# Selective scan block: the handling of the transposed-u (`u_T`) group in the final unit of the last batch, on the tensor and scalar engines

A Trainium2 kernel in raw Bass, reviewed for correctness before it was run.

## The reference

~~~python
import numpy as np
import jax
import jax.numpy as jnp
def _softmax(x, axis=-1):
    return jax.nn.softmax(x, axis=axis)
def _gelu(x):
    return jax.nn.gelu(x, approximate=True)
def _silu(x):
    return jax.nn.silu(x)
def _sigmoid(x):
    return jax.nn.sigmoid(x)
def _layernorm(x, axis=-1, eps=1e-05):
    m = jnp.mean(x, axis=axis, keepdims=True)
    v = jnp.var(x, axis=axis, keepdims=True)
    return (x - m) / jnp.sqrt(v + eps)
def _scatter_add(tgt, idx, src, axis=0):
    return tgt.at[idx].add(src)
def _segment_sum(src, seg, n):
    return jax.ops.segment_sum(src, seg, n)
kernel_name = 'mk_prb_d1_jaxref_r4_49d362'
def setup_inputs(seed: int=0):
    np.random.seed(seed)
    _w = jnp.asarray
    def _L0_attn_setup():
        import jax, jax.numpy as jnp
        import numpy as np
        from functools import partial
        H = 512
        DI = 1024
        N = 16
        K = 4
        R = 128
        B = 2
        L = 256
        def _silu(v):
            return v * jax.nn.sigmoid(v)
        def _mamba_fwd(x, Win, Wconv, bconv, Wx, Wdt, bdt, Wout, A_log, D):
            sg = jax.lax.stop_gradient
            proj = jnp.einsum('blh,eh->bel', x, Win)
            hs, gate = (proj[:, :DI], proj[:, DI:])
            hs = jax.lax.conv_general_dilated(hs, Wconv, window_strides=(1,), padding=[(K - 1, 0)], dimension_numbers=('NCH', 'OIH', 'NCH'), feature_group_count=DI)
            hs = _silu(hs + bconv[None, :, None])
            ssm_p = jnp.einsum('bdl,pd->blp', hs, Wx)
            dt_in, Bm, Cm = (ssm_p[..., :R], ssm_p[..., R:R + N], ssm_p[..., R + N:])
            dt = jax.nn.softplus(jnp.einsum('blr,dr->bld', dt_in, Wdt) + bdt)
            dt = jnp.transpose(dt, (0, 2, 1))
            A = -jnp.exp(A_log)
            dA = jnp.exp(A[None, :, None, :] * dt[:, :, :, None])
            dBu = sg(dt[:, :, :, None] * Bm[:, None, :, :]) * hs[:, :, :, None]
            dA = sg(dA)
            Cm = sg(Cm)
            xs = (jnp.transpose(dA, (2, 0, 1, 3)), jnp.transpose(dBu, (2, 0, 1, 3)), jnp.transpose(Cm, (1, 0, 2)))
            h0 = jnp.zeros((x.shape[0], DI, N), jnp.float32)
            def step(h, inp):
                dA_t, dBu_t, C_t = inp
                h = dA_t * h + dBu_t
                y = jnp.einsum('bdn,bn->bd', h, C_t)
                return (h, y)
            _, ys = jax.lax.scan(step, h0, xs)
            y = jnp.transpose(ys, (1, 2, 0))
            y = y + hs * D[None, :, None]
            y = y * _silu(gate)
            y = y / 2.0 + sg(y / 2.0)
            return jnp.einsum('bdl,hd->blh', y, Wout)
        key = jax.random.key(seed)
        ks = jax.random.split(key, 10)
        s = 0.02
        return {'x': jax.random.normal(ks[0], (B, L, H), jnp.float32), 'Win': jax.random.normal(ks[1], (2 * DI, H), jnp.float32) * s, 'Wconv': jax.random.normal(ks[2], (DI, 1, K), jnp.float32) * 0.2, 'bconv': jax.random.normal(ks[3], (DI,), jnp.float32) * 0.1, 'Wx': jax.random.normal(ks[4], (R + 2 * N, DI), jnp.float32) * s, 'Wdt': jax.random.normal(ks[5], (DI, R), jnp.float32) * s, 'bdt': jax.random.normal(ks[6], (DI,), jnp.float32) * 0.1, 'Wout': jax.random.normal(ks[7], (H, DI), jnp.float32) * s, 'A_log': jnp.log(jnp.broadcast_to(jnp.arange(1, N + 1, dtype=jnp.float32), (DI, N))), 'D': jnp.ones((DI,), jnp.float32)}
    _L0_attn_in = _L0_attn_setup()
    def _L0_ffn_setup():
        import jax, jax.numpy as jnp
        import numpy as np
        BF16 = jnp.bfloat16
        E4M3 = jnp.float8_e4m3fn
        FEATURES = 512
        HIDDEN = 2048
        B, S = (4, 512)
        def _qdot(x, w, out_dtype=BF16):
            return jnp.dot(x.astype(E4M3), w.astype(E4M3), preferred_element_type=out_dtype)
        key = jax.random.key(seed)
        k1, k2, k3 = jax.random.split(key, 3)
        x = jax.random.normal(k1, (B, S, FEATURES), dtype=BF16)
        w_gating = jax.random.normal(k2, (2, FEATURES, HIDDEN), dtype=jnp.float32) / np.sqrt(FEATURES)
        w_linear = jax.random.normal(k3, (HIDDEN, FEATURES), dtype=jnp.float32) / np.sqrt(HIDDEN)
        return {'x': x, 'w_gating': w_gating, 'w_linear': w_linear}
    _L0_ffn_in = _L0_ffn_setup()
    _d = {'L0_attn_x': _L0_attn_in['x'], 'L0_attn_Win': _L0_attn_in['Win'], 'L0_attn_Wconv': _L0_attn_in['Wconv'], 'L0_attn_bconv': _L0_attn_in['bconv'], 'L0_attn_Wx': _L0_attn_in['Wx'], 'L0_attn_Wdt': _L0_attn_in['Wdt'], 'L0_attn_bdt': _L0_attn_in['bdt'], 'L0_attn_Wout': _L0_attn_in['Wout'], 'L0_attn_A_log': _L0_attn_in['A_log'], 'L0_attn_D': _L0_attn_in['D'], 'L0_ffn_w_gating': _L0_ffn_in['w_gating'], 'L0_ffn_w_linear': _L0_ffn_in['w_linear']}
    _x0 = _d['L0_attn_x']
    _d['L0_attn_x'] = jax.random.normal(jax.random.fold_in(jax.random.key(seed), 1), (4, 512, 512), dtype=_x0.dtype)
    del _x0
    return _d
def reference(L0_attn_x, L0_attn_Win, L0_attn_Wconv, L0_attn_bconv, L0_attn_Wx, L0_attn_Wdt, L0_attn_bdt, L0_attn_Wout, L0_attn_A_log, L0_attn_D, L0_ffn_w_gating, L0_ffn_w_linear):
    def _L0_attn_ref(x, Win, Wconv, bconv, Wx, Wdt, bdt, Wout, A_log, D):
        import jax, jax.numpy as jnp
        import numpy as np
        from functools import partial
        H = 512
        DI = 1024
        N = 16
        K = 4
        R = 128
        B = 2
        L = 256
        def _silu(v):
            return v * jax.nn.sigmoid(v)
        def _mamba_fwd(x, Win, Wconv, bconv, Wx, Wdt, bdt, Wout, A_log, D):
            sg = jax.lax.stop_gradient
            proj = jnp.einsum('blh,eh->bel', x, Win)
            hs, gate = (proj[:, :DI], proj[:, DI:])
            hs = jax.lax.conv_general_dilated(hs, Wconv, window_strides=(1,), padding=[(K - 1, 0)], dimension_numbers=('NCH', 'OIH', 'NCH'), feature_group_count=DI)
            hs = _silu(hs + bconv[None, :, None])
            ssm_p = jnp.einsum('bdl,pd->blp', hs, Wx)
            dt_in, Bm, Cm = (ssm_p[..., :R], ssm_p[..., R:R + N], ssm_p[..., R + N:])
            dt = jax.nn.softplus(jnp.einsum('blr,dr->bld', dt_in, Wdt) + bdt)
            dt = jnp.transpose(dt, (0, 2, 1))
            A = -jnp.exp(A_log)
            dA = jnp.exp(A[None, :, None, :] * dt[:, :, :, None])
            dBu = sg(dt[:, :, :, None] * Bm[:, None, :, :]) * hs[:, :, :, None]
            dA = sg(dA)
            Cm = sg(Cm)
            xs = (jnp.transpose(dA, (2, 0, 1, 3)), jnp.transpose(dBu, (2, 0, 1, 3)), jnp.transpose(Cm, (1, 0, 2)))
            h0 = jnp.zeros((x.shape[0], DI, N), jnp.float32)
            def step(h, inp):
                dA_t, dBu_t, C_t = inp
                h = dA_t * h + dBu_t
                y = jnp.einsum('bdn,bn->bd', h, C_t)
                return (h, y)
            _, ys = jax.lax.scan(step, h0, xs)
            y = jnp.transpose(ys, (1, 2, 0))
            y = y + hs * D[None, :, None]
            y = y * _silu(gate)
            y = y / 2.0 + sg(y / 2.0)
            return jnp.einsum('bdl,hd->blh', y, Wout)
        return _mamba_fwd(x, Win, Wconv, bconv, Wx, Wdt, bdt, Wout, A_log, D)
    def _L0_ffn_ref(x, w_gating, w_linear):
        import jax, jax.numpy as jnp
        import numpy as np
        BF16 = jnp.bfloat16
        E4M3 = jnp.float8_e4m3fn
        FEATURES = 512
        HIDDEN = 2048
        B, S = (4, 512)
        def _qdot(x, w, out_dtype=BF16):
            return jnp.dot(x.astype(E4M3), w.astype(E4M3), preferred_element_type=out_dtype)
        ff_gate = _qdot(x, w_gating[0])
        gate_value = jax.nn.gelu(ff_gate)
        ff1 = _qdot(x, w_gating[1])
        activations = gate_value * ff1
        outputs = _qdot(activations, w_linear)
        return outputs
    x = L0_attn_x
    xn = _layernorm(x, axis=-1)
    x = x + _L0_attn_ref(xn, L0_attn_Win, L0_attn_Wconv, L0_attn_bconv, L0_attn_Wx, L0_attn_Wdt, L0_attn_bdt, L0_attn_Wout, L0_attn_A_log, L0_attn_D) + _L0_ffn_ref(xn, L0_ffn_w_gating, L0_ffn_w_linear)
    return x
_drawn_inputs = setup_inputs
def setup_inputs(seed=0):
    import zlib
    import numpy as np
    out = dict(_drawn_inputs(seed))
    spreads = {'L0_attn_D': (1.0, 0.2)}
    factors = {}
    for name, (base, spread) in spreads.items():
        noise = np.random.default_rng([zlib.crc32(name.encode()), seed]).standard_normal(out[name].shape)
        drawn = base * np.exp(spread * noise) if base else spread * noise
        out[name] = jnp.asarray(drawn.astype(out[name].dtype))
    for name, factor in factors.items():
        out[name] = (out[name] * factor).astype(out[name].dtype)
    return out
~~~

## The kernel before

This version deadlocked:

~~~text
DeadlockException: Deadlock detected!
simulate(): machine quiescent with 6 timeline(s) still parked — deadlock:
  core 0 I-10767: parked on SemWait { wait: SyncWait { sync_type: semaphore, id: 199, ant_name: Some("u_T_ready"), wait_mode: sem_ge_imm, wait_value: Some(33), wait_reg: None }, receive_overhead_ns: 12 }
  core 0 I-10871: parked on SemWait { wait: SyncWait { sync_type: semaphore, id: 96, ant_name: Some("barrier_Pool_Activation_PE_DVE_SP_gather"), wait_mode: sem_ge_imm, wait_value: Some(4), wait_reg: None }, receive_overhead_ns: 8 }
  core 0 I-2489: parked on SemWait { wait: SyncWait { sync_type: semaphore, id: 217, ant_name: Some("out_b_added"), wait_mode: sem_ge_imm, wait_value: Some(17), wait_reg: None }, receive_overhead_ns: 0 }
  core 0 I-4297: parked on SemWait { wait: SyncWait { sync_type: semaphore, id: 205, ant_name: Some("gate_mm"), wait_mode: sem_ge_imm, wait_value: Some(32), wait_reg: None }, receive_overhead_ns: 4 }
  core 0 I-7549: parked on SemWait { wait: SyncWait { sync_type: semaphore, id: 201, ant_name: Some("dbu_mm"), wait_mode: sem_ge_imm, wait_value: Some(155), wait_reg: None }, receive_overhead_ns: 7 }
  core 0 I-7551: parked on DeviceAcquire { device: Engine { engine: DVE, component: WAIT_STAGE }, role: OTHER, parts: DeviceParts { mask: 65535, mode: 0 } }
  The program has branches, so an instruction said to be still to come may never run.
[cut]
~~~

Parts that the change does not touch are left out, as marked.

~~~python
from contextlib import ExitStack
import concourse.bass as bass
from concourse import mybir
F32 = mybir.dt.float32
F32R = mybir.dt.float32r
BF16 = mybir.dt.bfloat16
FP8 = mybir.dt.float8e4
U8 = mybir.dt.uint8
ALU = mybir.AluOpType
ACT = mybir.ActivationFunctionType
P = 128
B, L, H = 4, 512, 512
DI, N, TAPS, R = 1024, 16, 4, 128
HID = 2048
T = B * L
HT = H // P
LT = L // P
KU = DI // P
EPS = 1e-5
FP8_MAX = 240.0
Z_CAP = 30.0
C_TAP, C_BCONV, C_BDT, C_D, NCOL = 0, 4, 5, 6, 7
CHUNK = 2048
CHUNKS = (2 * H // P * HID + HID // P * H) // CHUNK
CHUNKS_PER_B = CHUNKS // B
NS = 2
G = N // NS
G_AHEAD = G - 2
G_PER_B = G_AHEAD // (B - 1)
SLOTS = 4
WINS = 4
DTS = 4
SWITCH, GATED, GELU = 6, 7, 2
DBUS, PRODS, HPS, DECAYS, SCALED = 5, 4, 6, 2, 2
POOL_LAG, PE_LAG, Z_AHEAD = 3, 4, 2
LIGHT, HEAVY = (0, 2, 3, 5, 7, 8, 10, 12), (0, 1, 3, 4, 6, 7, 9, 10, 12)
POOLED = (LIGHT, HEAVY, HEAVY, HEAVY, HEAVY, HEAVY, LIGHT, LIGHT)
FEW, MANY = (5, 9, 13), (4, 6, 9, 11, 14)
BY_SCALE = (MANY, FEW, FEW, FEW, FEW, (5, 8, 11, 14), MANY, MANY)
# ... lines 40 to 57 left out
OWN, BY_POOL = others(POOLED), others(BY_SCALE)
PROD, HP, DBU, SCALE = Ring(OWN, PRODS), Ring(POOLED, HPS), Ring(BY_POOL, DBUS), Ring(BY_SCALE, SCALED)
DECAY = Ring(BY_SCALE, DECAYS)
ADDED = [{n: [m for m in POOLED[k] if min(m + PE_LAG, N - 1) == n] for n in range(N)} for k in range(KU)]
BANKS = 2
HIDS = (3, 3, 3, 3, 4)
FFN_UNITS, MOST = len(HIDS), max(HIDS)
FFN, FFN_COPIED = (5, 5, 5, 5, 4), (10, 10, 10, 10, 8)
OUT_B, OUT_B_ADDED = (11, -3, -3, -3), (15, 4, 4, 4)
GATE = (12, 11, 11, 11, 12, 12, 12, 10)
U_T, U_T_AFTER = (4, 5, 5, 5, 12, 6, 5, 5), (0, 0, 0, 0, 0, 0, 0, 0)
U_T_COPIED = {(0, 8): 0, (1, 9): 1, (2, 9): 2, (3, 9): 3, (5, 1): 4, (5, 10): 5, (6, 9): 6, (7, 9): 7}
OUT_A_LIN = {4: (), 5: (("out_a", 0, -3), ("lin", 0, 8), ("out_a", 1, 10)),
             6: (("out_a", 2, -3), ("lin", 1, 5), ("lin", 2, 9)), 7: (("out_a", 3, -3), ("lin", 3, 6))}
MADE = {group[:2]: k for k in OUT_A_LIN for group in OUT_A_LIN[k]}
OUT_A_ADDED = {(5, 4): 0, (5, 15): 1, (6, 4): 2, (7, 4): 3}
LIN_COPIED = {(5, 15): 0, (6, 12): 1, (6, 15): 2, (7, 13): 3}
GELU_USED = (4, 4, 4, 4, 4)
BACK = 4
def build(nc, x, xT, win_hs, win_gate, wdt, wx, cols, alog, wffn, wout, outT):
    dram = [nc.dram_tensor(name, shape, dt, kind="Internal").ap() for name, shape, dt in (
        ("xnT_d", [B, P, HT * L], F32), ("xn8_d", [B, P, HT * L], U8), ("unit_d", [B * KU, P, 3 * L], F32),
        ("bc_d", [B, 2 * N, L], F32), ("w8_d", [CHUNKS, P, CHUNK], U8))]
    with ExitStack() as both:
        ident = both.enter_context(nc.sbuf_tensor("ident", [P, P], F32))
        neg_a = both.enter_context(nc.sbuf_tensor("neg_a", [P, KU, N], F32))
        b_head = both.enter_context(nc.sbuf_tensor("b_head", [P, G_AHEAD * NS, L], F32))
        c_head = both.enter_context(nc.sbuf_tensor("c_head", [P, G_AHEAD * NS, L], F32))
        unit = both.enter_context(nc.sbuf_tensor("unit", [P, 2, 3, L], F32))
        bT_all = both.enter_context(nc.sbuf_tensor("bT_all", [P, B, LT, N], F32))
        b_head_loaded = both.enter_context(nc.semaphore("b_head_loaded"))
        c_loaded = [both.enter_context(nc.semaphore(f"c_loaded{g}")) for g in range(G)]
        unit_loaded = [both.enter_context(nc.semaphore(f"unit_loaded{i}")) for i in range(2)]
# ... lines 91 to 93 left out
def block_a(nc, x, win_hs, wx, wdt, cols, alog, wffn, ident, neg_a, ahead, dram):
    xnT_d, xn8_d, unit_d, bc_d, w8_d = dram
    b_head, c_head, unit, bT_all, b_head_loaded, c_loaded, unit_loaded = ahead
    with ExitStack() as ctx:
        def sb(name, shape, dt=F32):
            return ctx.enter_context(nc.sbuf_tensor(name, shape, dt))
        def ps(name, shape):
            return ctx.enter_context(nc.psum_tensor(name, shape, F32))
        def sem(name):
            return ctx.enter_context(nc.semaphore(name))
# ... lines 104 to 168 left out
        def _(sp):
# ... lines 170 to 172 left out
            def load_x(b):
                tiles = x_rest[:, (b - 1) * LT:b * LT, :] if b else xn
                sp.dma_start(tiles, x[b * L:(b + 1) * L, :].rearrange("(t p) h -> p t h", p=P)
                             ).then_inc(x_rest_loaded if b else x_loaded, 16)
            def load_chunk(c):
                sp.dma_start(wf[:, :], row(wffn, c)).then_inc(wf_loaded, 16)
# ... lines 179 to 194 left out
            def body(b, last):
# ... lines 196 to 210 left out
                for k in range(KU):
# ... lines 212 to 215 left out
                    if last and k < G_AHEAD:
                        sp.dma_start(c_head[:, k * NS:(k + 1) * NS, :].rearrange("p n l -> p (n l)"),
                                     bc_d[0:1, N + k * NS:N + (k + 1) * NS, :].rearrange("o n l -> o (n l)").broadcast_to([P, NS * L])
                                     ).then_inc(c_loaded[k], 16)
                    elif last:
                        u = k - G_AHEAD
                        sp.dma_start(unit[:, u, :, :].rearrange("p w l -> p (w l)"), row(unit_d, u)).then_inc(unit_loaded[u], 16)
# ... lines 223 to 264 left out
        def _(dve):
            LN_LINKS, CONV_LINKS = 7, TAPS - 2
# ... lines 267 to 362 left out
        def _(act):
# ... lines 364 to 393 left out
            def body(b, last):
# ... lines 395 to 439 left out
                act.wait_ge(bT_mm, b + 1)
                nc.scalar.activation(bT_all[:, b:b + 1, :, :] if last else bT_all[:, bass.ds(b, 1), :, :],
                                     tp[0][:, 0:LT * 2 * N].rearrange("p (o t n) -> p o t n", o=1, t=LT)[:, :, :, 0:N],
                                     ACT.Copy).then_inc(bT_copied, 1)
            run_batches(act, body)
        @block.tensor
        def _(pe):
# ... lines 447 to 482 left out
            def body(b, last):
# ... lines 484 to 515 left out
                if not last:
                    pe.wait_ge(xnT_ready, b * HT + HT + HT - 1 + 2)
                else:
                    pe.wait_ge(bT_copied, B)
                pe.sem_inc(waited, 1)
# ... lines 521 to 524 left out
def pe_pieces(k):
# ... lines 526 to 532 left out
    if k < HT:
        group(OUT_B[k], "out_b", k)
    else:
        for name, h, first in OUT_A_LIN[k]:
            group(first, name, h)
# ... lines 538 to 550 left out
def block_b(nc, xT, win_gate, wout, outT, ident, neg_a, ahead, dram):
# ... lines 552 to 554 left out
    with ExitStack() as ctx:
        def sb(name, shape, dt=F32):
            return ctx.enter_context(nc.sbuf_tensor(name, shape, dt))
        def ps(name, shape):
            return ctx.enter_context(nc.psum_tensor(name, shape, F32))
        def sem(name):
            return ctx.enter_context(nc.semaphore(name))
# ... lines 562 to 632 left out
        def slot_left(ring, done, b, k, n):
            (k, n), wrapped = ring.before(k, n)
            return done, ring.count(b, k, n) + (0 if wrapped else ring.total)
        def scanned_before(ring, b, k, n):
            (k, n), wrapped = ring.before(k, n)
            return scanned, (b * KU + k - (KU if wrapped else 0)) * N + n + 1
        def unit_loads(b, k):
            return b * (16 * KU // 2) + 16 * (k // 2) + 16
# ... lines 641 to 653 left out
        def _(sp):
# ... lines 655 to 667 left out
                    tile = sum(HIDS[:k]) + j
                    at = (k % 2 * MOST + j) * (CHUNK // 2)
                    sp.dma_start(w8_sb[:, at:at + CHUNK // 2],
                                 w8_d[tile // 2, :, tile % 2 * (CHUNK // 2):(tile % 2 + 1) * (CHUNK // 2)]).then_inc(wffn_loaded[k % 2], 16)
            def load_wlin():
                sp.dma_start(w8_sb[:, :].rearrange("p (c n) -> p c n", c=HID // P * H // CHUNK),
                             w8_d[HID // P // 2:CHUNKS, :, :].rearrange("c p n -> p c n")).then_inc(wlin_loaded, 16)
            def load_xnT(b):
                sp.dma_start(xnT[:, :, :].rearrange("p k l -> p (k l)"), row(xnT_d, b)).then_inc(xnT_loaded, 16)
            def load_xn8(b):
                sp.dma_start(xn8[:, :, :].rearrange("p k l -> p (k l)"), row(xn8_d, b)).then_inc(xn8_loaded, 16)
            def load_acc(b, h):
                sp.dma_start(acc[:, h, :], xT[h * P:(h + 1) * P, bass.ds(b * L, L)]).then_inc(acc_loaded[h], 16)
            def store_out(b, h):
                wait(out_b_added, b * HT + h + 1 + HT)
                sp.dma_start(outT[h * P:(h + 1) * P, bass.ds(b * L, L)], acc[:, h, :]).then_inc(out_stored[h], 16)
            load_xn8(0)
            load_wffn(0)
            load_wgate(0)
            load_xnT(0)
            for g in range(G_AHEAD, G):
                load_states(0, g, b_all, 0, b_loaded)
                load_states(0, g, c_all, N, c_loaded)
            load_wgate(1)
            load_wffn(1)
            sp.dma_start(wout_sb[:, :, :], wout).then_inc(wout_loaded, 16)
            for h in range(HT):
                load_acc(0, h)
            def loads(b, k, opening):
                u = b * KU + k
                last_batch = isinstance(b, int) and not opening
                if not (opening and k == 0) and not (last_batch and k == KU - 1):
                    wait(da_ready, u * N)
                    wait(dbu_ready, DBU.until(b, k))
                    wait(prod_used, PROD.until(b, k) - len(OWN[k - 1]) + 1 + PROD.total)
                    load_unit(u + 1, (k + 1) % 2)
                    wait(gate_mm, u)
                    load_wgate((k + 1) % KU)
                if k < FFN_UNITS - 1 and not (opening and k == 0):
                    wait(ffn_mm, ffn_groups(b, k))
                    load_wffn(k + 1)
                if k == FFN_UNITS:
                    wait(ffn_mm, ffn_groups(b, k))
                    load_wlin()
                    if not last_batch:
                        load_xn8(b + 1)
                if k == KU - 1 and not last_batch:
                    for g in range(G):
                        wait(dbu_ready, DBU.until(b, k, (g + 1) * NS))
                        load_states(b + 1, g, b_all, 0, b_loaded)
                        wait(prod_ready, PROD.until(b, k, (g + 1) * NS))
                        wait(hp_ready, HP.until(b, k, (g + 1) * NS))
                        load_states(b + 1, g, c_all, N, c_loaded)
                        if g == 5:
                            wait(lin_mm, b * HT + HT)
                            load_wffn(0)
                            wait(gate_mm, u + 1)
                            load_xnT(b + 1)
            def outs(b, k):
                store_out(b - 1, k)
                wait(out_stored[k], b * 16)
                load_acc(b, k)
            for k in range(HT):
                loads(0, k, True)
            with sp.Fori(0, B - 1) as b:
                for k in range(HT, KU):
                    loads(b, k, False)
                for k in range(HT):
                    loads(b + 1, k, False)
                    outs(b + 1, k)
            for k in range(HT, KU):
                loads(B - 1, k, False)
            for h in range(HT):
                store_out(B - 1, h)
            for h in range(HT):
                wait(out_stored[h], 16 * B)
        @block.scalar
        def _(act):
            def sum_of(b, k):
                act.wait_ge(hp_used, HP.until(b, k + 1) + HP.total)
                nc.scalar.activation(y_t[:, :], yT[k % 2][:, :], ACT.Copy).then_inc(y_t_ready, 1)
            def scale_u(b, k, n, opening):
                act.wait_ge(u_T_ready, b * KU + k + 1)
                act.wait_ge(bT_ready, b + 1)
                act.wait_ge(*slot_left(SCALE, dbu_mm, b, k, n))
                for t in range(LT):
                    ins = nc.scalar.activation(scaled[:, SCALE.slot(k, n), t * P:(t + 1) * P], u_T[:, k % 2, t * P:(t + 1) * P], ACT.Copy,
                                               scale=bT[:, t, n:n + 1])
                ins.then_inc(scaled_ready, 1)
            def body(b, k, opening):
                u = b * KU + k
                before = (k - 1) % KU
                first = opening and k == 0
                for n in range(N):
                    if n == GELU and 1 <= k <= FFN_UNITS:
                        act.wait_ge(ffn_copied, ffn_groups(b, k))
                        tiles = gate_bf[:, 0:HIDS[k - 1], :]
                        nc.scalar.activation(tiles, tiles, ACT.Gelu_apprx_tanh).then_inc(gelu_ready, 1)
                        nc.scalar.preload_act_table_set("natural_log_exp_and_others")
                    if n == SWITCH and first:
                        nc.scalar.activation(ident_bf[:, :], ident[:, :], ACT.Copy).then_inc(ident_bf_ready, 1)
                    if n == SWITCH and not first:
                        if k == 0:
                            sum_of(b - 1, before)
                        else:
                            sum_of(b, before)
                        act.wait_ge(gate_mm, u)
                        if not (opening and k == 1):
                            act.wait_ge(y2_ready, u - 1)
                        nc.scalar.activation(sg[:, :], mm[plan[(before, "gate", 0)][0]][:, :], ACT.Silu).then_inc(sg_ready, 1)
                        nc.scalar.preload_act_table_set("natural_log_exp_and_others")
                    if n == 0:
                        act.wait_ge(unit_loaded[k % 2], unit_loads(b, k))
                    if n == 1 and first:
                        act.wait_ge(u_T_mm, 1)
                        nc.scalar.activation(u_T[:, 0, :], yT[1][:, :], ACT.Copy).then_inc(u_T_ready, 1)
                    if n == 1 and k == 0:
                        nc.scalar.activation(bT[:, :, :].rearrange("p (o t) n -> p o t n", o=1),
                                             bT_all[:, 0:1, :, :] if opening else bT_all[:, bass.ds(b, 1), :, :],
                                             ACT.Copy).then_inc(bT_ready, 1)
                    if (k, n) in U_T_COPIED and not (isinstance(b, int) and b == B - 1 and U_T_COPIED[k, n] == KU - 1):
                        made = U_T_COPIED[k, n]
                        act.wait_ge(u_T_mm, b * KU + made + 2)
                        nc.scalar.activation(u_T[:, (made + 1) % 2, :], mm[plan[(made, "u_T", 0)][0]][:, :],
                                             ACT.Copy).then_inc(u_T_ready, 1)
                    if n + Z_AHEAD in BY_SCALE[k]:
                        scale_u(b, k, n + Z_AHEAD, opening)
                    target = da[n % SLOTS][:, :]
                    if n in BY_SCALE[k]:
                        target = decay[:, DECAY.slot(k, n), :]
                        if not (opening and DECAY.before(k, n)[1]):
                            act.wait_ge(*scanned_before(DECAY, b, k, n))
                    elif n >= SLOTS:
                        act.wait_ge(*state_left(b, k, n - SLOTS))
                    elif k > 0:
                        act.wait_ge(*state_left(b, k - 1, n - SLOTS + N))
                    elif not opening:
                        act.wait_ge(*state_left(b - 1, KU - 1, n - SLOTS + N))
                    nc.scalar.activation(target, unit[:, k % 2, 0, :], ACT.Exp,
                                         scale=neg_a[:, k, n:n + 1]).then_inc(da_ready, 1)
                    if k < FFN_UNITS and 0 <= n - FFN_COPIED[k] < 2 * HIDS[k]:
                        at = n - FFN_COPIED[k]
                        if at == 0 and not first:
                            act.wait_ge(act8_ready, b * FFN_UNITS + k)
                        act.wait_ge(ffn_mm, ffn_groups(b, k) + at + 1)
                        nc.scalar.activation((gate_bf, up_bf)[at % 2][:, at // 2, :], mm[plan[(k, "ffn", at)][0]][:, :],
                                             ACT.Copy).then_inc(ffn_copied, 1)
                    if (k, n) in LIN_COPIED:
                        h = LIN_COPIED[k, n]
                        act.wait_ge(lin_mm, b * HT + h + 1)
                        act.wait_ge(out_b_mm, b * HT + HT)
                        nc.scalar.activation(ffn_bf[:, h, :], mm[plan[(MADE["lin", h], "lin", h)][0]][:, :], ACT.Copy).then_inc(lin_copied, 1)
            run_units(act, body)
            act.wait_ge(gate_mm, B * KU)
            act.wait_ge(y2_ready, B * KU - 1)
            nc.scalar.activation(sg[:, :], mm[plan[(KU - 1, "gate", 0)][0]][:, :], ACT.Silu).then_inc(sg_ready, 1)
            sum_of(B - 1, KU - 1)
        @block.gpsimd
        def _(pool):
            def body(b, k, opening):
                u = b * KU + k
                for n in range(N):
                    if n == 0:
                        pool.wait_ge(unit_loaded[k % 2], unit_loads(b, k))
                    if n in BY_POOL[k]:
                        if k == 0 and (n % NS == 0 or n - 1 not in BY_POOL[k]):
                            if n >= G_AHEAD * NS:
                                pool.wait_ge(b_loaded[n // NS], b * 16 + 16)
                            elif not opening:
                                pool.wait_ge(b_loaded[n // NS], b * 16)
                            elif n == 0:
                                pool.wait_ge(b_head_loaded, 16 * (B - 1))
                        if not (opening and DBU.before(k, n)[1]):
                            pool.wait_ge(*scanned_before(DBU, b, k, n))
                        nc.gpsimd.tensor_tensor(dbu[:, DBU.slot(k, n), :], unit[:, k % 2, 1, :], b_all[n // NS][:, n % NS, :],
                                                ALU.mult).then_inc(dbu_ready, 1)
                    m = n - POOL_LAG
                    if m in POOLED[k]:
                        tile = hp[:, HP.slot(k, m), :]
                        pool.wait_ge(scanned, u * N + m + 1)
                        if k == 0 and (m % NS == 0 or m - 1 not in POOLED[k]):
                            pool.wait_ge(c_loaded[m // NS], b * 16 + 16)
                        nc.gpsimd.tensor_tensor(tile, tile, c_all[m // NS][:, m % NS, :], ALU.mult).then_inc(hp_ready, 1)
            run_units(pool, body)
        @block.vector
        def _(dve):
            def times_c(b, k, n):
                dve.wait_ge(scanned, (b * KU + k) * N + n + 1)
                dve.wait_ge(*slot_left(PROD, prod_used, b, k, n))
                if k == 0 and (n % NS == 0 or n - 1 not in OWN[k]):
                    dve.wait_ge(c_loaded[n // NS], b * 16 + 16)
                nc.vector.tensor_tensor(prod[:, PROD.slot(k, n), :], da[n % SLOTS][:, :], c_all[n // NS][:, n % NS, :],
                                        ALU.mult).then_inc(prod_ready, 1)
            def gated(u, k):
                dve.wait_ge(back_mm, u + 1)
                dve.wait_ge(sg_ready, u + 1)
                nc.vector.tensor_tensor(y2[:, k, :], yT[k % 2][:, :], sg[:, :], ALU.mult).then_inc(y2_ready, 1)
            def add_first_half(b, h):
                dve.wait_ge(acc_loaded[h], b * 16 + 16)
                dve.wait_ge(out_a_mm, b * HT + h + 1)
                nc.vector.tensor_tensor(acc[:, h, :], mm[plan[(MADE["out_a", h], "out_a", h)][0]][:, :], acc[:, h, :],
                                        ALU.add).then_inc(out_a_added, 1)
            def add_second_half(b, h, bank):
                dve.wait_ge(out_b_mm, b * HT + h + 1 + HT)
                dve.wait_ge(out_a_added, b * HT + h + 1)
                nc.vector.tensor_tensor(acc[:, h, :], bank[:, :], acc[:, h, :], ALU.add).then_inc(out_b_added, 1)
            def body(b, k, opening):
                u = b * KU + k
                first = opening and k == 0
                for n in range(N):
                    dve.wait_ge(da_ready, u * N + n + 1)
                    state = da[n % SLOTS][:, :]
                    given = state, dbu[:, DBU.slot(k, n), :] if n in BY_POOL[k] else None
                    if n in BY_POOL[k]:
                        dve.wait_ge(dbu_ready, DBU.count(b, k, n))
                    else:
                        dve.wait_ge(dbu_mm, SCALE.count(b, k, n) + SCALE.total)
                        given = decay[:, DECAY.slot(k, n), :], state
                    if n in POOLED[k]:
                        dve.wait_ge(*slot_left(HP, hp_used, b, k, n))
                        state = hp[:, HP.slot(k, n), :]
                    nc.vector.tensor_tensor_scan(state, given[0], given[1], 0.0, ALU.mult, ALU.add).then_inc(scanned, 1)
                    if n > 0 and n - 1 in OWN[k]:
                        times_c(b, k, n - 1)
                    elif n == 0 and k > 0:
                        times_c(b, k - 1, N - 1)
                    elif n == 0 and not opening:
                        times_c(b - 1, KU - 1, N - 1)
                    if k < HT and n == OUT_B_ADDED[k] and not opening:
                        add_second_half(b - 1, k, mm[plan[(k, "out_b", k)][0]])
                    if 1 <= k <= FFN_UNITS and n == GELU_USED[k - 1]:
                        tiles = gate_bf[:, 0:HIDS[k - 1], :]
                        dve.wait_ge(gelu_ready, b * FFN_UNITS + k)
                        nc.vector.tensor_tensor(tiles, tiles, up_bf[:, 0:HIDS[k - 1], :], ALU.mult).then_inc(act_bf_ready, 1)
                    if 1 <= k <= FFN_UNITS and n == GELU_USED[k - 1] + 1:
                        dve.wait_ge(act_bf_ready, b * FFN_UNITS + k)
                        dve.sem_inc(waited, 1)
                        nc.vector.tensor_scalar(act8[:, sum(HIDS[:k - 1]):sum(HIDS[:k]), :].bitcast(FP8), gate_bf[:, 0:HIDS[k - 1], :],
                                                FP8_MAX, -FP8_MAX, ALU.min, ALU.max, saturate=False).then_inc(act8_ready, 1)
                    if n == GATED and not first:
                        gated(u - 1, (k - 1) % KU)
                    if (k, n) in OUT_A_ADDED:
                        add_first_half(b, OUT_A_ADDED[k, n])
            run_units(dve, body)
            times_c(B - 1, KU - 1, N - 1)
            gated(B * KU - 1, KU - 1)
            for h in range(HT):
                add_second_half(B - 1, h, last_banks[h])
        @block.tensor
        def _(pe):
            def back(u, k):
                pe.wait_ge(y_t_ready, u + 1)
                for t in range(LT):
                    ins = nc.tensor.transpose(yT[k % 2][:, t * P:(t + 1) * P], y_t[:, t * P:(t + 1) * P], ident[:, :])
                ins.then_inc(back_mm, 1)
            def project_out(bank, h, c, first):
                return nc.tensor.matmul(bank[:, :], wout_sb[:, c, h * P:(h + 1) * P], y2[:, c, :],
                                        start=(c == first), stop=(c == KU // 2 - 1))
            def add_ffn(bank, b, h):
                pe.wait_ge(ident_bf_ready, 1)
                pe.wait_ge(lin_copied, b * HT + h + 1)
                return nc.tensor.matmul(bank[:, :], ident_bf[:, :], ffn_bf[:, h, :], start=False, stop=True)
            def take_bank(b, k, group, opening):
                bank, befores = plan[(k,) + group]
                for i, ((kb, name, at), wrapped) in enumerate(befores):
                    if not (opening and (wrapped or name == "out_b")) and not (i and name == "out_b"):
                        pe.wait_ge(*bank_read(b - 1 if wrapped else b, kb, name, at))
                    if name != "out_b" and not (opening and wrapped):
                        break
                return mm[bank]
            def turn_u(bank, slot):
                for t in range(LT):
                    ins = nc.tensor.transpose(bank[:, t * P:(t + 1) * P], unit[:, slot, 1, t * P:(t + 1) * P], ident[:, :])
                ins.then_inc(u_T_mm, 1)
            def turn_scaled(b, k, n):
                pe.wait_ge(scaled_ready, SCALE.count(b, k, n))
                pe.wait_ge(*state_left(b, k, n - SLOTS))
                for t in range(LT):
                    ins = nc.tensor.transpose(da[n % SLOTS][:, t * P:(t + 1) * P], scaled[:, SCALE.slot(k, n), t * P:(t + 1) * P],
                                              ident[:, :])
                ins.then_inc(dbu_mm, 1)
            group_bank = {}
            def beside(b, k, piece, opening):
                name, h, c = piece
                if name == "out_b" and opening:
                    return
                if name == "u_T":
                    if isinstance(b, int) and b == B - 1 and k == KU - 1:
                        return
                    bank = take_bank(b, k, (name, h), opening)
                    if k < KU - 1:
                        pe.wait_ge(unit_loaded[(k + 1) % 2], unit_loads(b, k + 1))
                    else:
                        pe.wait_ge(unit_loaded[0], unit_loads(b + 1, 0))
                    turn_u(bank, (k + 1) % 2)
                    return
                if name == "ffn":
                    j, s = divmod(h, 2)
                    if h == 0:
                        pe.wait_ge(wffn_loaded[k % 2], wffn_loads(b, k))
                        if k == 0:
                            pe.wait_ge(xn8_loaded, b * 16 + 16)
                    bank = take_bank(b, k, (name, h), opening)
                    pe.sem_inc(waited, 1)
                    for f in range(HT):
                        ins = nc.tensor.matmul(bank[:, :], wffn[:, k % 2, j, f, s, :].bitcast(FP8), xn8[:, f, :].bitcast(FP8),
                                               start=(f == 0), stop=(f == HT - 1))
                    ins.then_inc(ffn_mm, 1)
                    return
                if c == 0:
                    group_bank[name] = take_bank(b, k, (name, h), opening)
                bank = group_bank[name]
                if name == "gate":
                    if c == 0:
                        pe.wait_ge(wgate_loaded[k % 2], unit_loads(b, k))
                        if k == 0:
                            pe.wait_ge(xnT_loaded, b * 16 + 16)
                    ins = nc.tensor.matmul(bank[:, :], wgate[:, k % 2, c * P:(c + 1) * P], xnT[:, c, :],
                                           start=(c == 0), stop=(c == 3))
                    done = gate_mm
                elif name == "lin":
                    if c == 0:
                        pe.wait_ge(wlin_loaded, b * 16 + 16)
                        pe.wait_ge(act8_ready, b * FFN_UNITS + FFN_UNITS)
                        pe.sem_inc(waited, 1)
                    for i in range(4 * c, 4 * c + 4):
                        ins = nc.tensor.matmul(bank[:, :], wlin[:, i, h * P:(h + 1) * P].bitcast(FP8), act8[:, i, :].bitcast(FP8),
                                               start=(i == 0), stop=(i == HID // P - 1))
                    done = lin_mm
                elif name == "out_a":
                    if c == 0:
                        pe.wait_ge(wout_loaded, 16)
                        pe.wait_ge(y2_ready, b * KU + KU // 2)
                    ins = project_out(bank, h, c, 0)
                    done = out_a_mm
                else:
                    if c == 0:
                        pe.wait_ge(y2_ready, b * KU)
                    ins = project_out(bank, h, KU // 2 + c, KU // 2)
                    if c == 3:
                        ins = add_ffn(bank, b - 1, h)
                    done = out_b_mm
                if c == 3:
                    ins.then_inc(done, 1)
            def add_state(k, product, last):
                for t in range(LT):
                    ins = nc.tensor.matmul(yT[k % 2][:, t * P:(t + 1) * P], product[:, t * P:(t + 1) * P], ident[:, :],
                                           start=False, stop=last, is_transpose=True, skip_group_check=True)
                return ins
            def body(b, k, opening):
                u = b * KU + k
                first = opening and k == 0
                before, *after = pe_pieces(k)
                for piece in before:
                    beside(b, k, piece, opening)
                pe.wait_ge(unit_loaded[k % 2], unit_loads(b, k))
                if not (opening and k < 2):
                    pe.wait_ge(y2_ready, u - 1)
                elif k == 1:
                    pe.wait_ge(u_T_ready, 1)
                for t in range(LT):
                    nc.tensor.matmul(yT[k % 2][:, t * P:(t + 1) * P], unit[:, k % 2, 2, t * P:(t + 1) * P], ident[:, :],
                                     start=(t == 0), stop=False, is_transpose=True, skip_group_check=True)
                for n, pieces in enumerate(after):
                    if n in OWN[k]:
                        pe.wait_ge(prod_ready, PROD.count(b, k, n))
                        add_state(k, prod[:, PROD.slot(k, n), :], False).then_inc(prod_used, 1)
                    for m in ADDED[k][n]:
                        pe.wait_ge(hp_ready, HP.count(b, k, m))
                        add_state(k, hp[:, HP.slot(k, m), :], m == POOLED[k][-1]).then_inc(hp_used, 1)
                    if n + SLOTS in BY_SCALE[k]:
                        turn_scaled(b, k, n + SLOTS)
                    if n == BACK and not first:
                        back(u - 1, (k - 1) % KU)
                    for piece in pieces:
                        beside(b, k, piece, opening)
            pe.sem_inc(prod_used, PROD.total)
            pe.sem_inc(hp_used, HP.total)
            pe.sem_inc(dbu_mm, SCALE.total)
            pe.wait_ge(unit_loaded[0], 16)
            turn_u(yT[1], 0)
            pe.sem_inc(out_b_mm, HT)
            pe.sem_inc(out_b_added, HT)
            run_units(pe, body)
            def begin(h):
                for c in range(KU // 2, KU - 1):
                    project_out(last_banks[h], h, c, KU // 2)
            pe.wait_ge(y2_ready, B * KU - 1)
            pe.wait_ge(lin_copied, B * HT)
            pe.wait_ge(sg_ready, B * KU)
            pe.wait_ge(out_a_added, B * HT)
            begin(0)
            begin(1)
            back(B * KU - 1, KU - 1)
            pe.wait_ge(prod_ready, B * PROD.total)
            begin(2)
            begin(3)
            pe.wait_ge(y2_ready, B * KU)
            for h in range(HT):
                project_out(last_banks[h], h, KU - 1, KU // 2)
                add_ffn(last_banks[h], B - 1, h).then_inc(out_b_mm, 1)
def kernel(L0_attn_x, L0_attn_Win, L0_attn_Wconv, L0_attn_bconv, L0_attn_Wx, L0_attn_Wdt, L0_attn_bdt,
           L0_attn_Wout, L0_attn_A_log, L0_attn_D, L0_ffn_w_gating, L0_ffn_w_linear):
    import numpy as np
    import concourse.bacc as bacc
    from concourse.bass_utils import run_bass_kernel_spmd
    x = np.asarray(L0_attn_x).reshape(T, H)
    win = np.asarray(L0_attn_Win).reshape(2, KU, P, HT, P)
    win_hs = win[0].transpose(3, 0, 2, 1).reshape(P, KU, HT * P)
    win_gate = win[1].transpose(0, 3, 2, 1).reshape(KU, P, HT * P)
    wdt = np.asarray(L0_attn_Wdt).T
    wx = np.asarray(L0_attn_Wx).reshape(R + 2 * N, KU, P).transpose(2, 1, 0)
    columns = [np.asarray(L0_attn_Wconv).reshape(DI, TAPS)]
# ... lines 1081 to 1094 left out
    args = [nc.dram_tensor(name, a.shape, mybir.dt.from_np(a.dtype), kind="ExternalInput").ap() for name, a in arrays.items()]
    outT = nc.dram_tensor("out", (H, T), F32, kind="ExternalOutput").ap()
# ... lines 1097 to 1100 left out
~~~

## The change

Every unit of the scan block transposes the next unit's `u` tile on the tensor engine into a shared PSUM bank, and the scalar engine copies it out to `u_T`. In the last unit of the last batch there is no next unit, and the earlier version skipped both the transposes and the copy. The new version runs both there too, on the `unit` slot that is already resident and without waiting for a load that is never issued. The counts of `u_T_mm` and `u_T_ready`, and the bank hand-over planned from them, are then the same in every batch.

~~~diff
--- before.py
+++ after.py
@@ -784,9 +784,9 @@
                     if n == 1 and k == 0:
                         nc.scalar.activation(bT[:, :, :].rearrange("p (o t) n -> p o t n", o=1),
                                              bT_all[:, 0:1, :, :] if opening else bT_all[:, bass.ds(b, 1), :, :],
                                              ACT.Copy).then_inc(bT_ready, 1)
-                    if (k, n) in U_T_COPIED and not (isinstance(b, int) and b == B - 1 and U_T_COPIED[k, n] == KU - 1):
+                    if (k, n) in U_T_COPIED:
                         made = U_T_COPIED[k, n]
                         act.wait_ge(u_T_mm, b * KU + made + 2)
                         nc.scalar.activation(u_T[:, (made + 1) % 2, :], mm[plan[(made, "u_T", 0)][0]][:, :],
                                              ACT.Copy).then_inc(u_T_ready, 1)
@@ -951,14 +951,12 @@
                 name, h, c = piece
                 if name == "out_b" and opening:
                     return
                 if name == "u_T":
-                    if isinstance(b, int) and b == B - 1 and k == KU - 1:
-                        return
                     bank = take_bank(b, k, (name, h), opening)
                     if k < KU - 1:
                         pe.wait_ge(unit_loaded[(k + 1) % 2], unit_loads(b, k + 1))
-                    else:
+                    elif not (isinstance(b, int) and b == B - 1):
                         pe.wait_ge(unit_loaded[0], unit_loads(b + 1, 0))
                     turn_u(bank, (k + 1) % 2)
                     return
                 if name == "ffn":
~~~

## The check

The check is the build for the chip, then a run in the instruction-level simulator with its race detector on. The run must end, and the outputs must be finite and agree with the reference within bounds. The ways it can end:

A. it passes
B. a data race: two accesses to the same memory (SBUF, PSUM or DRAM) that nothing orders, a PSUM bank conflict among them
C. a semaphore race: a wait that different increments can meet, or an increment or clear that is not ordered with a wait and can change what the wait sees
D. deadlock or hang: instructions wait on each other for ever, whether the build finds the cycle, the simulator stops, or the run times out
E. NaN or inf turns up in an output or on the way
F. wrong values: finite, but they differ from the reference by more than the check allows
G. a read of memory that was never written or still holds another tile's data, or an access out of bounds
H. the build refuses the kernel: no space, an operand or instruction that the hardware rules do not allow, or a check of the builder such as low-precision accumulation
I. the chip stops the program with an error

## The review, before the run

**What stalled before.** The trace shows a wait on `u_T_ready` >= 33, and the engines can be placed from the other waits.
- The scalar engine is past its units, at `act.wait_ge(gate_mm, B * KU)` = 32.
- The vector engine waits for `dbu_mm` >= 155. SCALE has 5+3+3+3+3+4+5+5 = 31 entries per batch, so 155 = 4·31 + 31 is its very last entry, state 14 of unit 31.
- `turn_scaled` for state 14 runs at n = 10 on the tensor engine, and the one for state 11 at n = 7. The tensor engine is therefore parked in between, in the `take_bank` of the gate group of k = 7.
- That group reuses the bank of the `u_T` group of k = 7, whose reader would make `u_T_ready` 3·8 + 7 + 2 = 33. Skipping the group left the count at 32.

**Counts after the change.** `u_T_mm` gets 1 from `turn_u(yT[1], 0)` and one per unit, 33 in all. The scalar engine waits for `b * KU + made + 2` = 24 + 7 + 2 = 33 at (7, 9). `u_T_ready` gets 1 at (0, 1) and 32 from `U_T_COPIED`, again 33. Both sides changed together, so no increment is missing or left over.

**New cycle?** The gate group waits for the scalar engine to reach (7, 9). Batches 0 to 2 have the same dependence and ran. The last batch waits for less, because the `unit_loaded[0]` wait is gone. The scalar engine needs only earlier states to reach n = 9, and `turn_scaled` for state 9 (n = 5) precedes the gate group. Closed.

**The skipped load wait.** `loads` issues nothing at `last_batch and k == KU - 1`, so a wait for `unit_loads(4, 0)` would hang; the `elif` removes it exactly there. Opening units use b = 0 and looped units a loop variable, so neither takes that branch.

**What the extra transposes read.** `turn_u(bank, (k + 1) % 2)` reads slot 0, which holds unit 30. The tensor engine waited for that load in unit 29's `u_T` piece and again at the start of unit 30. No later DMA writes slot 0. The data is written, finite and ordered.

**The bank.** `take_bank` waits for the previous reader as in every batch. The scalar engine reads after `u_T_mm`, and the gate matmuls overwrite with `start=(c == 0)` after `u_T_ready` 33. The Trainium skill's PSUM page says two engines on one bank and quadrant collide; these waits keep them apart.

**`u_T` itself.** The copy writes slot 0. Its last readers are the `scale_u` calls of unit 30, earlier on the same engine. Unit 31 reads slot 1. Nothing reads the extra result, so values cannot change.

**The tail, never reached before.**
- `gate_mm` 32 releases the last Silu, which also needs `y2_ready` 31 from (7, 7).
- `sum_of` needs the last `hp_used`, added at n = 15 after product 15; the vector engine makes product 15 in its closing `times_c`.
- The tensor engine's `begin(0)` waits for `lin_copied` 16, `sg_ready` 32 and `out_a_added` 16, which cover the readers of lin, gate and out_a. The `u_T` reader is covered by the gate's own wait.
- `back` waits for `y_t_ready` 32, and `gated(31)` for `back_mm` 32.
- `out_b_mm` ends at 4 + 12 + 4 = 20 against waits of 17 to 20. `out_b_added` is the same, matching `store_out`.

No cycle there.

**Other checks.** `wgate_loaded[1]` reaches 256 = `unit_loads(3, 7)`. `y_t`, `sg`, `y2`, `gate_bf` and the `decay` and `scaled` rings each have a wait on their previous reader. Scan operands are right in both forms: (`da`, `dbu`) and (`decay`, transposed product). No shape, dtype or allocation changes, so the build sees nothing new.

**Least trusted place.** The tail's `last_banks`, whose definition is left out. The waits before `begin(0)` and `begin(1)` fit the two `mm` banks. The `prod_ready` wait before `begin(2)` fits state banks whose last readers are the vector engine's scans and products.

Chances: A 0.83, B 0.05, C 0.02, D 0.05, E 0.01, F 0.02, G 0.01, H 0.01, I 0.00.

Forecast: A

## The result

The version passed the check. It also gave the right result on a Trainium2 chip.

## Why

**What the failed run fixes.** The stalled run names `u_T_ready` >= 33. `scale_u` asks for at most `b * KU + k + 1` = 32, so the waiter is a bank hand-over in `take_bank` on the tensor engine. The vector engine's `dbu_mm` >= 155 is 4·31 + 31, the last entry of SCALE: state 14 of unit 31. So `turn_scaled` for state 11, at n = 7, had run, and the one for state 14, at n = 10, had not. By the printed starts (`out_a` -3, `u_T` 5, `lin` 6, `GATE` 10) the group still to open is the gate; the part of `pe_pieces` that places it is left out, so that it opens before the `turn_scaled` at n = 10 is read from the stall.

In code order, the tensor engine stood ahead of the gate matmuls of unit 31. The scalar engine had passed (7, 9), where the guard skipped the copy, and stood at its closing `act.wait_ge(gate_mm, B * KU)`. No increment of `u_T_ready` was left in its program. The vector engine waited for a transpose behind the gate wait, and the sync engine for `out_b_added` 17, which the vector engine's tail makes.

**Both sides of the count.** `u_T_mm` now ends at 1 + 32 = 33, which meets `act.wait_ge(u_T_mm, b * KU + made + 2)` = 24 + 7 + 2. `u_T_ready` ends at 1 + 32 = 33, which releases the gate. Two slips (not run) show why both guards had to go. With only the tensor engine's guard removed, `u_T_ready` stays at 32 and the gate parks as before. With only the scalar engine's removed, `u_T_mm` stays at 32 and the scalar engine parks at (7, 9).

**The load that does not exist.** `loads` skips the unit load under `last_batch and k == KU - 1`. `unit_loaded[0]` therefore ends at 16 loads of 16, or 256. Keeping a plain `else` would wait for `unit_loads(4, 0)` = 272 and hang (not run). The new `elif not (isinstance(b, int) and b == B - 1)` drops exactly that wait.

**What is read instead.** `turn_u(bank, (k + 1) % 2)` reads slot 0, which holds unit 30. The tensor engine waited for that load in unit 29's `u_T` piece and again on entering unit 30. The last load, at unit 30, goes to slot 1. The data is therefore written and nothing is overwriting it.

**The bank and `u_T`.** The scalar engine reads the bank after `u_T_mm` 33, and the gate overwrites it after `u_T_ready` 33. The copy lands in `u_T` slot 0, last read by `scale_u` of unit 30 earlier on the same engine. Unit 31 reads slot 1, so no result depends on the extra copy.

**Order around the copy.** At (7, 9) the copy stands before `scale_u` for state 11, and `turn_scaled` for state 11 on the tensor engine waits for that `scale_u`. So the extra transposes must be issued before the tensor engine reaches that `turn_scaled`. `U_T` places them at 5 in k = 7, early enough. Placed behind it, the two engines would wait for each other (not run).

**The tail.** Only the passing run completes the code after unit 31; in the stalled run the scalar and sync engines stood at their first waits there. The counts fit: `y2_ready` 31 from (7, 7), `sg_ready` 32, `y_t_ready` 32, `back_mm` 32, and `out_b_mm` and `out_b_added` 20 each.

**Not settled.** That the gate reuses the `u_T` bank is inferred from the counts and from the stall. The choice of `last_banks` is supported by the passing runs alone. No run shows what the four extra transposes and one copy cost, or whether a plan without that group in the last batch would also work.

## On a chip

The passing check reported no PSUM bank conflict between unordered accesses; if two engines did meet on one bank and quadrant, the Trainium skill's PSUM page says the chip does not stall there but raises a collision error and can return wrong data. Here the chip run was right too, which is evidence for the timings of that run but no proof, since a wrong extra copy would not show in the output; the semaphore order in the code (`u_T_mm` 33, then `u_T_ready` 33) does not depend on timing.

## The review in hindsight

The forecast was right. The deciding step was reading the old stall as numbers: 33 as the reader of the `u_T` group of unit 31, and 155 as state 14 of that unit, which placed the tensor engine at the gate's `take_bank`. "Both sides changed together, so no increment is missing or left over" then followed from the counts 33 and 33. The separate check that a wait for `unit_loads(4, 0)` would hang, and that slot 0 still holds unit 30, closed two ways the repair itself could have failed.

The paragraph on a new cycle could have been tighter. It says the scalar engine "needs only earlier states to reach n = 9", which is loose (at n = 6 it also waits for `gate_mm` 31, made in unit 30) but right in substance, and it does not mention that the copy stands before `scale_u` for state 11, for which the tensor engine waits at n = 7. That order is what makes the early place of the extra transposes necessary. It did not change the conclusion.

## What to carry to other kernels

When a last trip skips a step that has no further use, list every wait counted from that step, including bank hand-overs computed by a plan; a skipped producer with an unchanged count parks the next user of the bank. Restoring such a step for its counts alone means checking at least these further things: its place in the order opens no new cycle of waits, the data it reads is resident, its destination has no live reader, and every load it still waits for is really issued. The values in a deadlock dump often pin the trip and the state exactly, so divide them out before reading on.
